# A change to a kernel

A Trainium2 kernel in Tile for eight cores. Each change is traced through the code before it is run; then its result is given, and at the end why.

## The inputs

From the reference program:

~~~python
kernel_name = 'mk_seq_postln_d1_jaxref_r8_3d908b'
~~~

The reference program's inputs, by name, type and shape, before any split over the cores:

~~~text
L0_attn_x: bfloat16 [4, 1024, 128]
L0_attn_ln_w: bfloat16 [128]
L0_attn_ln_b: bfloat16 [128]
L0_attn_W_in: bfloat16 [128, 512]
L0_attn_conv_w: bfloat16 [256, 1, 4]
L0_attn_conv_b: bfloat16 [256]
L0_attn_W_xproj: bfloat16 [256, 136]
L0_attn_W_dt: bfloat16 [8, 256]
L0_attn_b_dt: bfloat16 [256]
L0_attn_A_log: bfloat16 [256, 64]
L0_attn_D: bfloat16 [256]
L0_attn_W_out: bfloat16 [256, 128]
L0_ffn_router_w: bfloat16 [4, 128, 4]
L0_ffn_router_b: bfloat16 [4, 4]
L0_ffn_ln_g: bfloat16 [4, 4, 128]
L0_ffn_ln_b: bfloat16 [4, 4, 128]
L0_ffn_w1: bfloat16 [4, 4, 128, 512]
L0_ffn_b1: bfloat16 [4, 4, 512]
L0_ffn_w2: bfloat16 [4, 4, 512, 128]
L0_ffn_b2: bfloat16 [4, 4, 128]
~~~

## The kernel

This version passes the check below.

~~~python
from contextlib import ExitStack
import concourse.bass as bass
import concourse.tile as tile
from concourse import mybir
from concourse.replica_groups import get_cc_xor_peer_info
DT = mybir.dt
F32, BF = DT.float32, DT.bfloat16
ALU = mybir.AluOpType
AF = mybir.ActivationFunctionType
AX = mybir.AxisListType
PSUM = bass.MemoryType.PSUM
T = 1024
NW = 34
TP = 1056
EPS = 1e-5
P8 = ("core_a", "core_b")
L0 = "L0_attn_"
LF = "L0_ffn_"
def input_shard_spec():
    return {
        L0 + "x": (P8, None, None),
        L0 + "W_dt": (None, "hbm"),
        L0 + "b_dt": ("hbm",),
        L0 + "A_log": ("hbm", None),
        L0 + "D": ("hbm",),
        L0 + "W_out": ("hbm", None),
    }
def _bc(ap, dim, n):
    a = [list(d) for d in ap.ap]
    a.insert(dim, [0, n])
    return bass.AP(ap.tensor, ap.offset, a)
def _ap(ap, dims):
    return bass.AP(ap.tensor, ap.offset, [list(ap.ap[0])] + [list(d) for d in dims])
def newton(V, pool, dst, var, n):
    a = pool.tile([128, n], F32, name="nw_a")
    b = pool.tile([128, n], F32, name="nw_b")
    y = pool.tile([128, n], F32, name="nw_y")
    V.tensor_scalar(a[:], var, EPS, None, op0=ALU.add)
    V.tensor_single_scalar(b[:].bitcast(DT.int32), a[:].bitcast(DT.int32), 1, op=ALU.arith_shift_right)
    V.tensor_scalar(y[:].bitcast(DT.int32), b[:].bitcast(DT.int32), -1.0, float(0x5F3759DF), op0=ALU.mult, op1=ALU.add)
    for k in range(3):
        V.tensor_tensor(b[:], y[:], y[:], ALU.mult)
        V.scalar_tensor_tensor(b[:], b[:], -0.5, a[:], op0=ALU.mult, op1=ALU.mult)
        V.scalar_tensor_tensor(dst[:] if k == 2 else y[:], b[:], 1.5, y[:], op0=ALU.add, op1=ALU.mult)
def kernel(tc, ins, outs):
    nc = tc.nc
    out = outs[0]
    i = {k[len(L0):] if k.startswith(L0) else k[len(LF):]: v for k, v in ins.items() if k.startswith(L0)}
    f = {k[len(LF):]: v for k, v in ins.items() if k.startswith(LF)}
    V, S, G, PE, SY = nc.vector, nc.scalar, nc.gpsimd, nc.tensor, nc.sync
    with ExitStack() as es:
        cst = es.enter_context(tc.tile_pool(name="cst", bufs=1))
        big = es.enter_context(tc.tile_pool(name="big", bufs=1))
        wk = es.enter_context(tc.tile_pool(name="wk", bufs=2))
        pid = nc.partition_id()
        h = pid % 2
        man = ExitStack()
        man.enter_context(tc.manual_schedule(engines={mybir.EngineType.PE, mybir.EngineType.Activation,
                                                      mybir.EngineType.DVE, mybir.EngineType.Pool}))
        x_sb = big.tile([128, 8, 128], BF, name="x_sb")
        xv = i["x"][0].rearrange("(t p) m -> p t m", p=128)
        wxi = big.tile([128, 2, 128], BF, name="wxi")
        wz = big.tile([128, 128], BF, name="wz")
        cw = big.tile([128, 2, 512], BF, name="cw")
        wx = big.tile([128, 2, 136], BF, name="wx")
        wdt = cst.tile([8, 128], BF, name="wdt")
        pp = cst.tile([128, 6], BF, name="pp")
        wout = big.tile([128, 128], BF, name="wout")
        alog = big.tile([128, 64], BF, name="alog")
        Win = i["W_in"]
        cwf = i["conv_w"].rearrange("d o k -> o (d k)")
        def col(eng, k, src):
            eng.dma_start(out=pp[:, k : k + 1], in_=src.rearrange("(d o) -> d o", o=1))
        offs = [h * 128, (1 - h) * 128]
        NL = "natural_log_exp_and_others"
        S.preload_act_table_set(NL)
        SY.dma_start(out=x_sb[:, 0:2], in_=xv[:, 0:2])
        SY.dma_start(out=cw[:, 0, :], in_=cwf[:, bass.ds(offs[0] * 4, 512)].broadcast_to([128, 512]))
        SY.dma_start(out=wxi[:, 0, :], in_=Win[:, bass.ds(offs[0], 128)])
        col(S, 0, i["ln_w"])
        col(S, 1, i["ln_b"])
        SY.dma_start(out=cw[:, 1, :], in_=cwf[:, bass.ds(offs[1] * 4, 512)].broadcast_to([128, 512]))
        SY.dma_start(out=wxi[:, 1, :], in_=Win[:, bass.ds(offs[1], 128)])
        col(SY, 4, i["conv_b"][bass.ds(offs[0], 128)])
        SY.dma_start(out=alog[:], in_=i["A_log"][:, :])
        col(SY, 5, i["conv_b"][bass.ds(offs[1], 128)])
        SY.dma_start(out=wx[:, 0, :], in_=i["W_xproj"][bass.ds(offs[0], 128), :])
        SY.dma_start(out=wx[:, 1, :], in_=i["W_xproj"][bass.ds(offs[1], 128), :])
        SY.dma_start(out=wdt[:], in_=i["W_dt"][:, :])
        col(SY, 2, i["b_dt"])
        SY.dma_start(out=x_sb[:, 2:8], in_=xv[:, 2:8])
        SY.dma_start(out=wz[:], in_=Win[:, bass.ds(h * 128 + 256, 128)])
        col(SY, 3, i["D"])
        SY.dma_start(out=wout[:], in_=i["W_out"][:, :])
        ones = cst.tile([128, 128], BF, name="ones")
        V.memset(ones[:], 1.0)
        ident = cst.tile([128, 128], BF, name="ident")
        G.affine_select(out=ident[:], in_=ones[:], pattern=[[-1, 128]], base=0, channel_multiplier=1,
                        compare_op=ALU.is_equal, fill=0.0)
        ec = cst.tile([128, 2], F32, name="ec")
        V.memset(ec[:], -0.5)
        epst = cst.tile([128, 1], F32, name="epst")
        V.memset(epst[:], EPS)
        u = big.tile([128, 2, TP], BF, name="u")
        sz = big.tile([128, T], BF, name="sz")
        dl = big.tile([128, TP], BF, name="dl")
        dtu = big.tile([128, TP], BF, name="dtu")
        Cb = big.tile([128, TP, 2], BF, name="Cb")
        yg1 = big.tile([128, TP], BF, name="yg1")
        xnT = big.tile([128, 3 + T], BF, name="xnT")
        V.memset(xnT[:, 0:3], 0.0)
        V.memset(u[:, :, T:], 0.0)
        V.memset(dl[:, T:], 0.0)
        V.memset(dtu[:, T:], 0.0)
        mj = cst.tile([128, 8], F32, name="mj")
        V.reduce_sum(mj[:], ident[:].rearrange("p (g a) -> p a g", a=8), axis=AX.X)
        mg = cst.tile([128, 8], F32, name="mg")
        V.reduce_sum(mg[:], ident[:].rearrange("p (d g a) -> p g d a", d=2, g=8), axis=AX.XY)
        mdh = cst.tile([128, 2], F32, name="mdh")
        V.reduce_sum(mdh[:], ident[:].rearrange("p (d a) -> p d a", d=2), axis=AX.X)
        i64 = cst.tile([128, 64], F32, name="i64")
        V.reduce_sum(i64[:], ident[:].rearrange("p (d r) -> p r d", d=2), axis=AX.X)
        ei = cst.tile([128, 64], F32, name="ei")
        V.memset(ei[:, 32:33], 0.0)
        V.tensor_copy(ei[:, 0:32], i64[:, 0:32])
        V.tensor_copy(ei[:, 33:64], i64[:, 32:63])
        mwq = cst.tile([128, 4], F32, name="mwq")
        V.reduce_sum(mwq[:], ei[:].rearrange("p (w t) -> p w t", t=16), axis=AX.X)
        mtf = cst.tile([128, 16], F32, name="mtf")
        V.reduce_sum(mtf[:], ei[:].rearrange("p (w t) -> p t w", t=16), axis=AX.X)
        mt = cst.tile([128, 16], BF, name="mt")
        V.tensor_copy(mt[:], mtf[:])
        ms1 = cst.tile([128, 1], F32, name="ms1")
        V.tensor_scalar(ms1[:], i64[:, 0:1], -1.0, 1.0, op0=ALU.mult, op1=ALU.add)
        mB0 = cst.tile([128, 4, 2], BF, name="mB0")
        mB1 = cst.tile([128, 4, 2], BF, name="mB1")
        xo = big.tile([128, 4, 128], BF, name="xo")
        snd = big.tile([128, 4, 128], BF, name="snd")
        rcv = big.tile([128, 4, 128], BF, name="rcv")
        res = big.tile([128, 4, 128], BF, name="res")
        every = big.tile([128, 8, 4, 128], BF, name="every")
        dA = [big.tile([128, 2, 64, 32], F32, name=f"dA{k}") for k in range(2)]
        for k in range(2):
            G.memset(dA[k][:, :, :, 0:1], 0.0)
        G.memset(every[:], 0.0)
        ps = es.enter_context(tc.tile_pool(name="ps", bufs=1, space=PSUM))
        st = big.tile([128, 8, 6], F32, name="st")
        mv = big.tile([128, 8, 2], F32, name="mv")
        rstd = big.tile([128, 8], F32, name="rstd")
        def ln_stats(t0, t1, act):
            for t in range(t0, t1):
                V.bn_stats(st[:, t, :], x_sb[:, t, :])
            for t in range(t0, t1):
                V.bn_aggr(mv[:, t, :], st[:, t, :])
            if not act:
                newton(V, wk, rstd[:, t0:t1], mv[:, t0:t1, 1], t1 - t0)
                return
            S.activation(rstd[:, t0:t1], mv[:, t0:t1, 1], AF.Ln, bias=epst[:, 0:1])
            S.activation(rstd[:, t0:t1], rstd[:, t0:t1], AF.Exp, scale=-0.5)
        def ln_apply(t0, t1, tag):
            pt = ps.tile([128, 128 * (t1 - t0)], BF, name="pt", tag=tag)
            for t in range(t0, t1):
                xh = wk.tile([128, 128], BF, name="xh", bufs=4)
                V.tensor_scalar(xh[:], x_sb[:, t, :], mv[:, t, 0:1], rstd[:, t : t + 1], op0=ALU.subtract, op1=ALU.mult)
                PE.transpose(pt[:, (t - t0) * 128 : (t - t0) * 128 + 128], xh[:], ident[:])
            V.tensor_scalar(xnT[:, 3 + t0 * 128 : 3 + t1 * 128], pt[:], ppf[:, 0:1], ppf[:, 1:2], op0=ALU.mult, op1=ALU.add)
        wck = big.tile([128, 2, 4, 128], BF, name="wck")
        def fold(eng, q):
            eng.tensor_tensor(wck[:, q], _bc(wxi[:, q, :], 1, 4), cw[:, q, :].rearrange("p (d k) -> p k d", k=4), ALU.mult)
        def conv(cs, q, tag):
            n = cs.stop - cs.start
            pc = ps.tile([128, n], F32, name="pc", tag=tag, bufs=2 if tag == "d" else 1)
            for k in range(4):
                PE.matmul(pc[:], wck[:, q, k, :], xnT[:, cs.start + k : cs.stop + k], start=k == 0, stop=k == 3)
            return S.activation(u[:, q, cs], pc[:], AF.Silu, bias=ppf[:, 4 + q : 5 + q])
        def gatez(cs, tag):
            pz = ps.tile([128, cs.stop - cs.start], F32, name="pz", tag=tag, bufs=2 if tag == "d" else 1)
            PE.matmul(pz[:], wz[:], xnT[:, 3 + cs.start : 3 + cs.stop], start=True, stop=True)
            S.activation(sz[:, cs], pz[:], AF.Silu)
        def delta(cs, E, tags, between=None):
            n = cs.stop - cs.start
            pr = ps.tile([8, n], F32, name="pr", tag=tags[0])
            for q in range(2):
                PE.matmul(pr[:], wx[:, q, 0:8], u[:, q, cs], start=q == 0, stop=q == 1)
            dr = wk.tile([8, n], BF, name="dr")
            if E is V:
                V.tensor_copy(dr[:], pr[:])
            else:
                S.copy(dr[:], pr[:])
            pd = ps.tile([128, n], F32, name="pd", tag=tags[1])
            PE.matmul(pd[:], wdt[:], dr[:], start=True, stop=True)
            if between:
                between()
            xx = wk.tile([128, n], F32, name="xx")
            ab = wk.tile([128, n], F32, name="ab")
            S.activation(ab[:], pd[:], AF.Abs, bias=ppf[:, 2:3])
            if E is V:
                V.tensor_scalar(xx[:], pd[:], ppf[:, 2:3], 0.0, op0=ALU.add, op1=ALU.max)
            else:
                S.activation(xx[:], pd[:], AF.Relu, bias=ppf[:, 2:3])
            S.activation(ab[:], ab[:], AF.Exp, scale=-1.0)
            S.activation(ab[:], ab[:], AF.Ln, bias=1.0)
            E.tensor_tensor(dl[:, cs], xx[:], ab[:], ALU.add)
            E.tensor_tensor(dtu[:, cs], dl[:, cs], u[:, 0, cs], ALU.mult)
        def cproj(cs, tag):
            pC = ps.tile([128, cs.stop - cs.start], F32, name="pC", tag=tag)
            for q in range(2):
                PE.matmul(pC[:], wcx[:, q, :], u[:, q, cs], start=q == 0, stop=q == 1)
            for d in range(2):
                S.copy(Cb[d * 64 : d * 64 + 64, cs, d], pC[d * 64 : d * 64 + 64, :])
        c0 = slice(0, 256)
        ln_stats(0, 2, True)
        nA = big.tile([128, 64], F32, name="nA")
        S.activation(nA[:], alog[:], AF.Exp)
        S.preload_act_table(AF.Silu)
        fold(V, 0)
        ppf = cst.tile([128, 6], F32, name="ppf")
        V.tensor_copy(ppf[:, 0:2], pp[:, 0:2])
        ln_apply(0, 2, "u0")
        fold(V, 1)
        V.tensor_copy(ppf[:, 4:6], pp[:, 4:6])
        Aw = big.tile([128, 8, 128], BF, name="Aw")
        Ad = big.tile([128, 2, 64], BF, name="Ad")
        for d in range(2):
            G.tensor_scalar(Ad[:, d, :], nA[:], mdh[:, d : d + 1], -1.0, op0=ALU.mult, op1=ALU.mult)
        for g in range(8):
            G.tensor_scalar(Aw[:, g, :], Ad[:].rearrange("p d n -> p (d n)"), mg[:, g : g + 1], None, op0=ALU.mult)
        conv(c0, 0, "d")
        first_silu = conv(c0, 1, "d")
        S.preload_act_table_set(NL)
        mjb = cst.tile([128, 8, 62], BF, name="mjb")
        V.tensor_copy(mjb[:], _bc(mj[:], 2, 62))
        V.tensor_tensor(mB0[:], _bc(mwq[:], 2, 2), _bc(mdh[:], 1, 4), ALU.mult)
        V.tensor_copy(ppf[:, 2:3], pp[:, 2:3])
        V.tensor_scalar(mB1[:], mB0[:], ms1[:], None, op0=ALU.mult)
        delta(c0, V, ("m", "u0"), lambda: ln_stats(2, 8, False))
        wcx = big.tile([128, 2, 128], BF, name="wcx")
        Dd = cst.tile([128, 2, 2, 64], BF, name="Dd")
        w1p = big.tile([128, 16, 512], BF, name="w1p")
        w2 = big.tile([128, 16, 4, 128], BF, name="w2")
        lgr = big.tile([32, 128], BF, name="lgr")
        b1r = big.tile([128, 512], BF, name="b1r")
        b2r = big.tile([128, 512], BF, name="b2r")
        rw = big.tile([128, 4, 4], BF, name="rw")
        rwf = big.tile([128, 4, 4], F32, name="rwf")
        rb = big.tile([1, 16], BF, name="rb")
        rbf = big.tile([1, 16], F32, name="rbf")
        onef = big.tile([1, 128], F32, name="onef")
        G.memset(onef[:], 1.0)
        lgf = big.tile([128, 2, 16], F32, name="lgf")
        tri = big.tile([128, 4, 4], F32, name="tri")
        identf = cst.tile([128, 128], F32, name="identf")
        id2 = cst.tile([128, 128], BF, name="id2")
        def bd_rows(cp):
            t0 = 62 * cp
            pb = ps.tile([128, 128], F32, name="pb", tag="m", bufs=1)
            for d in range(2):
                for q in range(2):
                    PE.matmul(pb[d * 64 : d * 64 + 64, 0:64], u[:, q, t0 : t0 + 64], wx[:, q, 8:72], start=q == 0, stop=q == 1)
            for d in range(2):
                PE.matmul(pb[d * 64 : d * 64 + 64, 64:128], dtu[:, t0 : t0 + 64], ident[:, d * 64 : d * 64 + 64], start=True, stop=True)
            bd = wk.tile([128, 128], BF, name="bd")
            S.copy(bd[:], pb[:])
            return bd
        def spread_delta(cp, E):
            t0 = 62 * cp
            dB = wk.tile([128, 8, 62], BF, name="dB")
            E.tensor_tensor(dB[:], _bc(dl[:, t0 + 1 : t0 + 63], 1, 8), mjb[:], ALU.mult)
            return dB
        def spread_bd(cp, bd, E1, E2):
            lB = wk.tile([128, 4, 2, 64], BF, name="lB", bufs=3)
            mB = mB0 if cp == 0 else mB1
            E1.tensor_tensor(lB[:].rearrange("p a b n -> p (a b) n"), _bc(bd[:, 0:64], 1, 8),
                             _bc(mB[:].rearrange("p a b -> p (a b)"), 2, 64), ALU.mult)
            rD = wk.tile([128, 64, 16], BF, name="rD", bufs=3)
            E2.tensor_tensor(rD[:], _bc(bd[:, 64:128], 2, 16), _bc(mt[:], 1, 64), ALU.mult)
            return lB, rD
        def decay(cp, g, dB):
            pa = ps.tile([128, 8, 64], F32, name="pa", tag="d", bufs=2)
            PE.matmul(pa[:, :, 0:62], Aw[:, g, :], dB[:], start=True, stop=True)
            return S.activation(dA[cp % 2][:, :, g * 8 : g * 8 + 8, 1:32].rearrange("p w j s -> p j w s"),
                         pa[:, :, 0:62].rearrange("p j (w s) -> p j w s", w=2), AF.Exp)
        NC = 17
        dBs, LR = {}, {}
        dBs[0] = spread_delta(0, V)
        bd0 = bd_rows(0)
        LR[0] = spread_bd(0, bd0, V, V)
        dBs[1] = spread_delta(1, V)
        for g in range(4):
            decay(0, g, dBs[0])
        bd1 = bd_rows(1)
        LR[1] = spread_bd(1, bd1, G, G)
        G.memset(rcv[:], 0.0)
        G.memset(Cb[0:64, :, 1:2], 0.0)
        G.memset(Cb[64:128, :, 0:1], 0.0)
        for q in range(2):
            G.tensor_copy(wcx[:, q].rearrange("p (d n) -> p d n", d=2), _bc(wx[:, q, 72:136], 1, 2))
        G.tensor_copy(ppf[:, 3:4], pp[:, 3:4])
        for d in range(2):
            for w in range(2):
                G.tensor_scalar(Dd[:, d, w, :], i64[:], ppf[:, 3:4], mdh[:, d : d + 1], op0=ALU.mult, op1=ALU.mult)
        late = []
        late.append(SY.dma_start(out=xo[:], in_=i["x"][0].rearrange("(t r p) m -> p t r m", p=128, r=2)[:, :, bass.ds(h, 1), :].rearrange("p t r m -> p t (r m)")))
        G.memset(b1r[:], 0.0)
        G.memset(b2r[:], 0.0)
        late.append(SY.dma_start(out=lgr[0:16], in_=f["ln_g"].rearrange("l e h -> (l e) h")))
        late.append(SY.dma_start(out=lgr[16:32], in_=f["ln_b"].rearrange("l e h -> (l e) h")))
        late.append(SY.dma_start(out=b1r[0:16], in_=f["b1"].rearrange("l e f -> (l e) f")))
        late.append(SY.dma_start(out=b2r[0:4], in_=f["b2"].rearrange("l e h -> l (e h)")))
        late.append(SY.dma_start(out=rw[:], in_=f["router_w"].rearrange("l h e -> h l e")))
        late.append(SY.dma_start(out=rb[:], in_=f["router_b"].rearrange("(o l) e -> o (l e)", o=1)))
        w1t = []
        for le in range(16):
            t = wk.tile([128, 512], BF, name="w1t", bufs=4)
            late.append(SY.dma_start(out=t[:], in_=f["w1"][le // 4, le % 4]))
            w1t.append(t)
            late.append(SY.dma_start(out=w2[:, le], in_=f["w2"][le // 4, le % 4].rearrange("(c f) h -> f c h", c=4)))
        for dm in late:
            tc.add_manual_dep(dm.ins, first_silu.ins.name, mybir.DependencyInfo(mybir.DependencyClass.Sync, mybir.DependencyReason.DATA), reason="late load")
        coll = es.enter_context(tc.collective(replica_groups=[list(range(8))], shared_outs=[rcv[:], every[:]], sems=8))
        def moe_consts():
            G.tensor_scalar(b1r[:], b1r[:], 1.0 / 128, None, op0=ALU.mult)
            G.tensor_copy(rwf[:], rw[:])
            G.tensor_copy(identf[:], ident[:])
            G.tensor_scalar(id2[:], ident[:], 2.0, None, op0=ALU.mult)
            G.memset(tri[:], 0.0)
            for e in range(1, 4):
                G.memset(tri[:, e, 0:e], 1e-30)
            G.tensor_copy(rbf[:], rb[:])
            pg = ps.tile([128, 32], BF, name="pg", tag="m")
            PE.transpose(pg[:], lgr[:], ident[0:32, 0:32])
            S.copy(lgf[:].rearrange("p a b -> p (a b)"), pg[:])
            G.tensor_tensor(lgf[:, 1], lgf[:, 1], lgf[:, 0], ALU.subtract)
            G.tensor_scalar(lgf[:, 1], lgf[:, 1], 1.0 / 128, None, op0=ALU.mult)
        lws = {}
        def moe_lw(le):
            lw = wk.tile([128, 128], BF, name="lw")
            G.tensor_scalar(lw[:], ident[:], lgf[:, 0, le : le + 1], lgf[:, 1, le : le + 1], op0=ALU.mult, op1=ALU.add)
            lws[le] = lw
        def moe_prep(le):
            pw = ps.tile([128, 512], F32, name="pw", tag="m")
            PE.matmul(pw[:], lws[le][:], w1t[le][:], start=True, stop=False)
            PE.matmul(pw[:], _ap(ident[:, le : le + 1], [(0, 128)]), b1r[:], start=False, stop=True)
            S.copy(w1p[:, le], pw[:])
        own = big.tile([128, 4, 128], F32, name="own")
        ygs = {}
        def gate(t, E):
            cs = slice(t * 256, t * 256 + 256)
            yg = wk.tile([128, 2, 128], BF, name="yg")
            E.tensor_tensor(yg[:].rearrange("p r m -> p (r m)"), yg1[:, cs], sz[:, cs], ALU.mult)
            ygs[t] = yg
        def send(t):
            yg = ygs[t]
            pq = ps.tile([128, 2, 128], F32, name="pq", tag="m")
            PE.matmul(pq[:, 0, :], yg[:, bass.ds(1 - h, 1), :].rearrange("p r m -> p (r m)"), wout[:], start=True, stop=True)
            PE.matmul(pq[:, 1, :], yg[:, bass.ds(h, 1), :].rearrange("p r m -> p (r m)"), wout[:], start=True, stop=False)
            PE.matmul(pq[:, 1, :], id2[:], xo[:, t, :], start=False, stop=True)
            S.copy(snd[:, t, :], pq[:, 0, :])
            S.copy(own[:, t, :], pq[:, 1, :])
            for arm in tc.SwitchCoreId([mybir.EngineType.Pool]):
                peer = get_cc_xor_peer_info(arm.logical, 1, node_id_4=arm.node_id_4)
                coll.remote_dma(rcv[:, t, :], snd[:, t, :], remote_sem=coll.sems[t], pid=peer.peer_pid,
                                routing_id=peer.peer_routing_id, dma_engine_mask=peer.peer_dma_mask)
                coll.wait_inc(coll.sems[t], bin(peer.peer_dma_mask).count("1"), acquire=[rcv[:, t, :]])
        x1 = big.tile([128, 4, 128], F32, name="x1")
        s6 = big.tile([128, 4, 6], F32, name="s6")
        m2 = big.tile([128, 4, 2], F32, name="m2")
        rs = big.tile([128, 4], F32, name="rs")
        ra = big.tile([128, 4, 128], F32, name="ra")
        def norm1(t, E):
            E.tensor_tensor(ra[:, t, :], own[:, t, :], rcv[:, t, :], ALU.add)
        def norm2(t):
            V.bn_stats(s6[:, t, :], ra[:, t, :])
            V.bn_aggr(m2[:, t, :], s6[:, t, :])
        def norm3(t, E):
            S.activation(rs[:, t : t + 1], m2[:, t, 1:2], AF.Ln, bias=epst[:, 0:1])
            S.activation(rs[:, t : t + 1], rs[:, t : t + 1], AF.Exp, scale=-0.5)
            E.tensor_scalar(x1[:, t, :], ra[:, t, :], m2[:, t, 0:1], rs[:, t : t + 1], op0=ALU.subtract, op1=ALU.mult)
        units = [(cp, w, jh) for cp in range(NC) for w in range(2 if cp < NC - 1 else 1) for jh in range(2)]
        hts, pus = {}, {}
        def drive(k):
            cp, w, jh = units[k]
            lB, rD = LR[cp]
            first = cp == 0 and w == 0
            pu = ps.tile([128, 32, 32], F32, name="pu", tag=f"u{jh}", bufs=1)
            for b in range(2):
                j0 = jh * 32 + b * 16
                for q in range(2):
                    PE.matmul(pu[:, b * 16 : b * 16 + 16, q * 16 : q * 16 + 16],
                              lB[:, w * 2 + q].rearrange("p d n -> p (d n)"), rD[:, j0 : j0 + 16, :],
                              start=q == 0, stop=q == 1 and first)
            if not first:
                for b in range(2):
                    j0 = jh * 32 + b * 16
                    src = hts[cp][:, 0, j0 : j0 + 16, 31] if w else hts[cp - 1][:, 1, j0 : j0 + 16, 31]
                    PE.matmul(pu[:, b * 16 : b * 16 + 16, 0], ident[:], src, start=False, stop=True)
            pus[k] = pu
        def scan(k):
            cp, w, jh = units[k]
            V.tensor_tensor_scan(hts[cp][:, w, jh * 32 : jh * 32 + 32, :].rearrange("p j s -> p (j s)"),
                                 dA[cp % 2][:, w, jh * 32 : jh * 32 + 32, :].rearrange("p j s -> p (j s)"),
                                 pus[k][:].rearrange("p j s -> p (j s)"), 0.0, ALU.mult, ALU.add)
        ENDS = (3, 4, 8, 12, 15, 16)
        pys = {"p": None, "p0": 0}
        def contract(cp, s0, s1):
            nw = 2 if cp < NC - 1 else 1
            t0 = 62 * cp
            ht = hts[cp]
            if pys["p"] is None:
                pys["p"] = ps.tile([128, 4, 32, 2, 2], F32, name="py", tag="y", bufs=1)
                pys["p0"] = cp
                npair = min(e for e in ENDS if e >= cp) - cp + 1
                for w in range(nw):
                    for d in range(2):
                        PE.matmul(pys["p"][0 : 64 * nw, 0:npair, :, w, d], Dd[:, d, 0:nw, :].rearrange("p w j -> p (w j)"),
                                  _ap(u[:, 0, 62 * cp + 31 * w :], [(62, npair), (1, 32)]), start=w == 0 and d == 0, stop=False)
            py = pys["p"]
            for s in range(s0, s1):
                PE.matmul(py[0 : 64 * nw, cp - pys["p0"], s, 0:nw], _ap(ht[:, 0, 0, s:], [(32, 64 * nw)]),
                          _ap(Cb[:, t0 + s :, :], [(62, nw), (1, 2)]), start=False, stop=s == 31 and cp in ENDS)
        def evict(cp):
            nw = 2 if cp < NC - 1 else 1
            py, p0 = pys["p"], pys["p0"]
            npair = cp - p0 + 1
            tb = 62 * p0
            for w in range(nw):
                for d in range(2):
                    S.copy(_ap(yg1[d * 64 : d * 64 + 64, tb + 31 * w :], [(62, npair), (1, 32)]),
                           py[w * 64 : w * 64 + 64, 0:npair, :, w, d])
            pys["p"] = None
        c1, c2 = slice(256, 512), slice(512, 1024)
        def rest(part):
            if part == 0:
                S.preload_act_table(AF.Silu)
                for c in (c1, c2):
                    for q in range(2):
                        conv(c, q, "d")
            elif part == 1:
                gatez(slice(0, 512), "d")
                gatez(slice(512, 1024), "d")
                S.preload_act_table_set(NL)
                delta(c1, G, ("m", "y"))
                delta(c2, G, ("m", "y"))
            else:
                for c in (slice(0, 512), c2):
                    cproj(c, "y")
        hts[0] = wk.tile([128, 2, 64, 32], BF, name="ht", bufs=3)
        drive(0)
        for g in range(4, 8):
            decay(0, g, dBs[0])
        ln_apply(2, 8, "y")
        todo = {}
        preps = 0
        for k, (cp, w, jh) in enumerate(units):
            slot = k % 4
            if slot == 0 and cp + 1 < NC:
                hts[cp + 1] = wk.tile([128, 2, 64, 32], BF, name="ht", bufs=3)
            if k + 1 < len(units):
                drive(k + 1)
            scan(k)
            if cp == 0:
                if slot < 2:
                    for g in range(slot * 4, slot * 4 + 4):
                        decay(1, g, dBs[1])
                else:
                    rest(slot - 2)
                if slot == 1:
                    bd = bd_rows(2)
                    dBs[2] = spread_delta(2, G)
                    LR[2] = spread_bd(2, bd, G, G)
            else:
                if cp == 1 and slot == 0:
                    rest(2)
                if cp + 1 < NC:
                    for g in (slot * 2, slot * 2 + 1):
                        last_exp = decay(cp + 1, g, dBs[cp + 1])
                n = 8 if cp < NC - 1 else 16
                contract(cp - 1, slot * n, slot * n + n)
                if slot == 1 and cp + 2 < NC:
                    bd = bd_rows(cp + 2)
                    dBs[cp + 2] = spread_delta(cp + 2, G)
                    LR[cp + 2] = spread_bd(cp + 2, bd, G, G)
                if slot == 2 and cp == 1:
                    moe_consts()
                    moe_lw(0)
                elif slot % 2 == 0 and 2 <= cp and preps < 16:
                    moe_prep(preps)
                    preps += 1
                    if preps < 16:
                        moe_lw(preps)
            for fn in todo.pop(k, []):
                fn()
            if cp >= 1 and k % 4 == (3 if cp < NC - 1 else 1) and cp - 1 in ENDS:
                evict(cp - 1)
                t = {4: 0, 8: 1, 12: 2}.get(cp - 1)
                if t is not None:
                    todo.setdefault(k + 1, []).append(lambda t=t: gate(t, G))
                    todo.setdefault(k + 2, []).append(lambda t=t: send(t))
                    todo.setdefault(k + 4, []).append(lambda t=t: norm1(t, G))
                    todo.setdefault(k + 7, []).append(lambda t=t: norm2(t))
                    todo.setdefault(k + 8, []).append(lambda t=t: norm3(t, G))
        for k in sorted(todo):
            for fn in todo[k]:
                fn()
        contract(NC - 1, 0, 32)
        evict(NC - 1)
        gate(3, V)
        send(3)
        man.close()
        ms = es.enter_context(tc.tile_pool(name="ms", bufs=2))
        o = out.rearrange("b (t r p) m -> p t r b m", r=2, p=128)
        def rsqrt(n, m):
            r = ms.tile([128, n], F32, name=f"r{n}", bufs=4)
            G.tensor_scalar(r[:], m[:, :, 1], EPS, None, op0=ALU.add)
            G.tensor_tensor(r[:], r[:], ec[:, 0:n], ALU.pow)
            return r
        def stats(src):
            n = src.shape[1]
            s = ms.tile([128, n, 6], F32, name=f"s{n}", bufs=4)
            m = ms.tile([128, n, 2], F32, name=f"m{n}", bufs=4)
            for t in range(n):
                V.bn_stats(s[:, t, :], src[:, t, :])
            for t in range(n):
                V.bn_aggr(m[:, t, :], s[:, t, :])
            return m, rsqrt(n, m)
        def norm(dst, src, m, r):
            for t in range(src.shape[1]):
                V.tensor_scalar(dst[:, t, :], src[:, t, :], m[:, t, 0:1], r[:, t : t + 1], op0=ALU.subtract, op1=ALU.mult)
        def route(l, x):
            n = x.shape[1]
            pf = ps.tile([128, n * 128], F32, name="pf", tag="m")
            for t in range(n):
                PE.transpose(pf[:, t * 128 : t * 128 + 128], x[:, t, :], identf[:])
            xf = ms.tile([128, n * 128], F32, name=f"xf{n}")
            S.copy(xf[:], pf[:])
            pl = ps.tile([128, n, 4], F32, name="pl", tag="m")
            for t in range(n):
                PE.matmul(pl[:, t, :], xf[:, t * 128 : t * 128 + 128], rwf[:, l, :], start=True, stop=False)
                PE.matmul(pl[:, t, :], onef[:], rbf[:, l * 4 : l * 4 + 4], start=False, stop=True)
            lo = ms.tile([128, n, 4], F32, name=f"lo{n}")
            V.tensor_copy(lo[:], pl[:])
            gt = ms.tile([128, n, 4, 4], F32, name=f"gt{n}")
            V.tensor_tensor(gt[:], _bc(lo[:], 3, 4), _bc(lo[:], 2, 4), ALU.subtract)
            V.tensor_tensor(gt[:], gt[:], _bc(tri[:], 1, n), ALU.is_lt)
            rk = ms.tile([128, n, 4], F32, name=f"rk{n}")
            V.reduce_sum(rk[:], gt[:], axis=AX.X)
            q0 = ms.tile([128, n, 4], F32, name=f"q0{n}")
            q1 = ms.tile([128, n, 4], F32, name=f"q1{n}")
            df = ms.tile([128, n, 4], F32, name=f"df{n}")
            G.tensor_scalar(q0[:], rk[:], 0.0, 0.5, op0=ALU.is_equal, op1=ALU.mult)
            G.tensor_scalar(q1[:], rk[:], 1.0, 0.5, op0=ALU.is_equal, op1=ALU.mult)
            G.tensor_tensor(df[:], q0[:], q1[:], ALU.subtract)
            G.tensor_tensor(q0[:], q0[:], q1[:], ALU.add)
            G.tensor_tensor(lo[:], lo[:], df[:], ALU.mult)
            th = ms.tile([128, n], F32, name=f"th{n}")
            cm = ms.tile([128, n, 4], F32, name=f"cm{n}")
            V.reduce_sum(th[:], lo[:], axis=AX.X)
            S.activation(th[:], th[:], AF.Tanh)
            G.tensor_tensor(df[:], df[:], _bc(th[:], 2, 4), ALU.mult)
            G.tensor_tensor(cm[:], df[:], q0[:], ALU.add)
            return cm
        def layer(l, x, first=None):
            n = x.shape[1]
            m, r = stats(x)
            xh = ms.tile([128, n, 128], BF, name=f"xhm{n}")
            norm(xh, x, m, r)
            pt = ps.tile([128, n * 128], BF, name="ptm", tag="y")
            for t in range(n):
                PE.transpose(pt[:, t * 128 : t * 128 + 128], xh[:, t, :], ident[:])
            xT = ms.tile([128, n * 128], BF, name=f"xT{n}")
            V.tensor_scalar(xT[:], pt[:], 1.0, None, op0=ALU.add)
            N = n * 128
            hh = ms.tile([128, 16, N], BF, name=f"hh{n}", bufs=2)
            per = 1024 // N
            for k in range(16 // per):
                ph = ps.tile([128, per, N], F32, name="ph", tag=f"u{k % 2}")
                for c in range(per):
                    fc = k * per + c
                    PE.matmul(ph[:, c, :], w1p[:, l * 4 + fc // 4, (fc % 4) * 128 : (fc % 4) * 128 + 128], xT[:], start=True, stop=True)
                a = S.activation(hh[:, k * per : k * per + per, :], ph[:], AF.Gelu)
                if first is not None:
                    tc.add_manual_dep(a.ins, first.ins.name, mybir.DependencyInfo(mybir.DependencyClass.NoSync, mybir.DependencyReason.DATA), reason="table order")
            cm = route(l, x)
            xn = ms.tile([128, n, 128], F32, name=f"xn{n}", bufs=4)
            for t in range(n):
                py2 = ps.tile([128, 512], F32, name="py2", tag="d", bufs=2)
                PE.matmul(py2[:], _ap(ident[:, l : l + 1], [(0, 128)]), b2r[:], start=True, stop=False)
                for e in range(4):
                    for c in range(4):
                        PE.matmul(py2[:, e * 128 : e * 128 + 128], hh[:, e * 4 + c, t * 128 : t * 128 + 128],
                                  w2[:, l * 4 + e, c, :], start=False, stop=e == 3 and c == 3)
                for e in range(4):
                    V.scalar_tensor_tensor(xn[:, t, :], py2[:, e * 128 : e * 128 + 128], cm[:, t, e : e + 1],
                                           x[:, t, :] if e == 0 else xn[:, t, :], op0=ALU.mult, op1=ALU.add)
            return xn
        GROUPS = [(0, 2), (2, 4)]
        norm1(3, V)
        norm2(3)
        r3 = rsqrt(1, m2[:, 3:4, :])
        V.tensor_scalar(x1[:, 3, :], ra[:, 3, :], m2[:, 3, 0:1], r3[:], op0=ALU.subtract, op1=ALU.mult)
        xs = [x1[:, a:b, :] for a, b in GROUPS]
        for l in range(4):
            for g in range(len(GROUPS)):
                xs[g] = layer(l, xs[g], last_exp if l == 0 else None)
        for g, (a, b) in enumerate(GROUPS):
            gs = slice(a, b)
            n = b - a
            fin = ms.tile([128, n, 128], F32, name="fin")
            V.tensor_tensor(fin[:], xs[g][:], x1[:, gs, :], ALU.add)
            m, r = stats(fin)
            norm(res[:, gs, :], fin, m, r)
            for arm in tc.SwitchCoreId([mybir.EngineType.Pool]):
                rank = arm.logical % 8
                if rank:
                    peer = get_cc_xor_peer_info(arm.logical, rank, node_id_4=arm.node_id_4)
                    coll.remote_dma(every[:, rank, gs, :], res[:, gs, :], remote_sem=coll.sems[4 + g], pid=peer.peer_pid,
                                    routing_id=peer.peer_routing_id, dma_engine_mask=peer.peer_dma_mask)
                else:
                    inc = sum(bin(get_cc_xor_peer_info(arm.logical ^ k, k, node_id_4=arm.node_id_4).peer_dma_mask).count("1") for k in range(1, 8))
                    coll.wait_inc(coll.sems[4 + g], inc, acquire=[every[:, :, gs, :]])
            SY.dma_start(out=o[:, gs, 0, 0, :], in_=res[:, gs, :])
            ev = every[:].rearrange("p (b r) t m -> p b r t m", r=2)
            for t in range(a, b):
                SY.dma_start(out=o[:, t, 1, :, :], in_=ev[:, :, 1, t, :])
                S.dma_start(out=o[:, t, 0, 1:, :], in_=ev[:, 1:, 0, t, :])
~~~

## The check

Each version is built for the chip and then run in the instruction-level simulator with its race detector on. The run must end, and the outputs must be finite and agree with the reference within bounds. A version can fail by a data race, a semaphore race, a deadlock, NaN or inf, wrong values, a read of memory that it has not written, or a refusal by the build. The simulator fills memory that was never written with NaN and refuses most reads of bytes that still belong to an earlier tile. Tile gives a tile its slot at its first write; tiles of one tag take their slots in the order in which the code first writes them, while other ready work may be reordered; a deadlock over slots is found when the kernel is built. The race detector takes semaphore waits and drains, with what follows from them, as order. Queue order serves between TensorE's matmuls and transposes, except in the row-tile case below; on another engine it does not order a compute instruction's write after an earlier compute instruction's read, whatever the distance. It also counts as data races, when nothing orders them, two engines on one PSUM bank and 32-partition quadrant, reads included; two matmuls from different row tiles of one tiling mode into one bank and quadrant; and two Pool instructions in which different Q7 cores both read or both write the same 16 partitions, the cores being counted from each operand's start partition. A wait on an engine's compute instruction covers its earlier compute instructions. Most reads of SBUF or PSUM bytes last written under another tensor's name are refused, padding included.

## Change 1, to the kernel above

~~~diff
--- before.py
+++ after.py
@@ -593,7 +593,7 @@
                     V.scalar_tensor_tensor(xn[:, t, :], py2[:, e * 128 : e * 128 + 128], cm[:, t, e : e + 1],
                                            x[:, t, :] if e == 0 else xn[:, t, :], op0=ALU.mult, op1=ALU.add)
             return xn
-        GROUPS = [(0, 2), (2, 4)]
+        GROUPS = [(0, 1), (1, 2), (2, 3), (3, 4)]
         norm1(3, V)
         norm2(3)
         r3 = rsqrt(1, m2[:, 3:4, :])
~~~

### Trace

1. The diff has one hunk. `GROUPS` goes from two pairs to four single blocks. Every `layer`, `stats`, `norm` and `route` call then runs with n = 1, and tags become `s1`, `m1`, `r1`, `xhm1`, `xT1`, `hh1`, `xf1`, `lo1`, `gt1`, `xn1`. Each layer calls `layer` four times. The final loop runs g = 0..3 and touches `coll.sems[4 + g]`, `res[:, gs, :]`, `every[:, rank, gs, :]` and the output DMAs.

2. Semaphores: do the indices fit? `tc.collective(..., sems=8)` gives 0..7. `send(t)` uses `coll.sems[t]` for t = 0..3. The final loop uses 4, 5, 6, 7. No index is shared, and each is waited for once with its own `inc`. This closes.

3. PSUM shapes: N = 128, `per = 1024 // N` = 8, and `range(16 // per)` has 2 trips. `ph` is [128, 8, 128] fp32, 4096 bytes, two banks under `u0` then `u1`, the same size as the former [128, 4, 256]. Each matmul writes 128 columns, so c = 0..3 lie in one bank and c = 4..7 in the next, with none crossing. Each has `start=True, stop=True`. The Trainium skill's PSUM page says such a start clears bits over the bank but not data, and no partial sum is open there. `fc` covers 0..7 and then 8..15, so all of `hh` is written. `pf` is 512 bytes, `pl` 16 bytes and `ptm` 256 bytes, each within a bank.

4. Operands with a unit dimension: `x1[:, a:b, :]` keeps three dimensions, so `x.shape[1]` = 1. `_bc(lo[:], 3, 4)` gives counts 128, 1, 4, 4. `_bc(lo[:], 2, 4)` and `_bc(tri[:], 1, n)` give the same counts. `m[:, :, 1]` is [128, 1], matching `r1` and `ec[:, 0:1]`. Engines and memories are unchanged: the Pool operations still take only SBUF tiles. SBUF use shrinks, since `hh1` is 4 KiB per slot where `hh2` was 8 KiB.

5. Slots of short-lived tags: `r1` has 4 slots and is now shared with `r3`. `r3` is released after the `tensor_scalar` that writes `x1[:, 3, :]`. The remaining `r1` tiles end in `norm`, within their own call. `s1`, `m1`, `xhm1`, `xT1`, `hh1` and the route tiles also end within their own layer call, so a later tile can wait for an earlier one without that earlier one needing it.

6. Slots of the tile that crosses layers: `xn = ms.tile([128, n, 128], F32, name=f"xn{n}", bufs=4)`. Its first write is
`V.scalar_tensor_tensor(xn[:, t, :], ..., x[:, t, :] if e == 0 else xn[:, t, :], ...)` with t = 0, e = 0. Can four slots serve four groups?
 - l = 0: x comes from `x1` in pool `big`. g = 0, 1, 2, 3 first-write xn(0,0)..xn(0,3), taking slots 0, 1, 2, 3. All four are full.
 - l = 1, g = 0: xn(1,0) is the fifth tile. It needs the release of one of xn(0,0)..xn(0,3).
 - xn(0,0) is read by `stats`, `norm`, the route transposes, and last by the e = 0 instruction above as `x[:, t, :]`. That instruction is the first write of xn(1,0).
 - xn(0,1), xn(0,2) and xn(0,3) are released only after the e = 0 instructions that first-write xn(1,1), xn(1,2) and xn(1,3). Tiles of one tag are first written in code order, so these come after xn(1,0).

7. Can reordering break the cycle? A release depends on all of the tile's accessors. The instruction needing a slot is itself an accessor of xn(0,0), and the other three releases lie behind later first writes. No order of other work frees a slot. The man context is closed before this code, but that only permits reordering of ready work.

8. Comparison with the old count, to test the reading: with two groups, xn(0,0), xn(0,1), xn(1,0) and xn(1,1) fill four slots. xn(2,0) then takes the slot of xn(0,0), whose last reader was in layer 1 and is already issued. That version has a free slot whenever it needs one; four groups would need a fifth.

9. Final exchange: `res[:, gs, :]` and `every[:, :, gs, :]` are disjoint between groups, and the DMA loop over t in a..b covers each t once. `fin` has 2 slots and ends in its own `norm`. Nothing here fails earlier.

10. Weighing: semaphores, shapes and banks close. The `xn1` slot cycle at layer 1, group 0 holds on every schedule and needs no data to appear. Tile's slot allocation is expected to find it while the kernel is built, so the forecast is a deadlock over slots, before any simulation.

Verdict before the run: it deadlocks (chance of passing: 3 in 100).

### Result

The version deadlocked.

~~~text
concourse.bass_interp.DeadlockException: Deadlock detected!
Tile py2_7119 (needed by I-7120, InstMatmult from kernel.py::587) is waiting for a slot of tag 'd' of pool 'ps' (bufs=2); all of that tag's slots are held by py2_6949, py2_7034.
Tile xn1_6948 (needed by I-6967, InstTensorScalarPtr from kernel.py::593) is waiting for a slot of tag 'xn1' (without tag= or offset=, a tile's tag is its name) of pool 'ms' (bufs=4); all of that tag's slots are held by xn1_6608, xn1_6693, xn1_6778, xn1_6863.
Tile cm1_7113 (needed by I-7117, InstTensorTensor from kernel.py::560) is waiting for a slot of tag 'cm1' (without tag= or offset=, a tile's tag is its name) of pool 'ms' (bufs=2); all of that tag's slots are held by cm1_6943, cm1_7028.
If the tiles on a line above must be live at the same time, raise bufs= for their tag or give some of them another tag.
Core 0, ins I-6968, InstTensorScalarPtr from kernel.py::593 deadlocked waiting for instruction I-6967, InstTensorScalarPtr from kernel.py::593 to complete in instruction I-6968
Core 0, ins I-6969, InstTensorScalarPtr from kernel.py::593 deadlocked waiting for instruction I-6968, InstTensorScalarPtr from kernel.py::593 to complete in instruction I-6969
Core 0, ins I-7054, In
~~~

## Trying a fix

Step 6 found the fault: `xn1_6948` is the fifth tile of tag `xn1`, its slots (bufs=4) held by `xn1_6608`, `xn1_6693`, `xn1_6778` and `xn1_6863`, and I-6967 must first-write it. A repair must supply at least a fifth slot.

~~~diff
--- before.py
+++ after.py
@@ -582,5 +582,5 @@
                     tc.add_manual_dep(a.ins, first.ins.name, mybir.DependencyInfo(mybir.DependencyClass.NoSync, mybir.DependencyReason.DATA), reason="table order")
             cm = route(l, x)
-            xn = ms.tile([128, n, 128], F32, name=f"xn{n}", bufs=4)
+            xn = ms.tile([128, n, 128], F32, name=f"xn{n}", bufs=8)
             for t in range(n):
                 py2 = ps.tile([128, 512], F32, name="py2", tag="d", bufs=2)
~~~

Eight slots hold two layers of four groups, so `xn(2,0)` is the first tile to reuse one, and `xn(0,0)` has had its last read by then. Eight slots of 512 bytes equal the former four of 1024, so space does not grow. The waits on `py2` and `cm1` should follow from the `xn1` wait, since those tiles end in their own layer. The risk left is a second fault in the four-part exchange, unseen so far because the build stopped earlier. Chance of passing: 90 in 100.

The patched version passed the check.

The run confirms that the patched version builds and passes, though it was not run on a chip. The patch cures the fault and adds no order. All four single-block groups stay, and nothing of the change is given up. The run does not show that eight slots are needed: by count five would do. A fifth slot is also not the only possible repair, as the try had it: if every layer after the first added its results into its own input tile, as the instructions for e = 1 to 3 already do with `xn`, four tiles would serve. That form was not run. No other tag needed mending, so the waits on `py2` and `cm1` were consequences, as forecast.

## Why change 1 failed

The check's text states the rule that decides the case: a tile gets its slot at its first write, and the first writes of one tag keep code order. So a slot whose release lies behind a blocked first write cannot free it. Before the change, two groups held two tiles while the next layer made two more, so four slots sufficed.

On a chip. The build stops while the instructions are being ordered, so no program exists and nothing reaches a chip.

The trace in hindsight. The forecast was right, and by the real cause. Step 6 decided it: the first write that lacks a slot is also the last reader of a holder. The message names four holders and that instruction.

The recount agrees with step 3 on `ph` at 4096 bytes, with step 4 on `hh1` at 4 KiB per slot, and with step 2 on indices 4 to 7 within `sems=8`.

The deadlock bears out step 7: no reordering freed a slot. The patched version has the same four groups and passed, so steps 2, 3, 4 and 9 hold there too. Step 6 did not follow the cycle on to `py2` and `cm1`, which are consequences. No step rested on left-out lines.

To carry over. When a change raises the number of groups kept live across layers, count for each tag whose tile is passed to the next layer the tiles held plus the one being first written, and check whether every release that could free a slot waits for that first write, as its own reader or behind a later first write of the tag.
